# A change to a kernel

A Trainium2 kernel in Tile. Each change is traced through the code before it is run; then its result is given, and at the end why.

## The inputs

From the reference program:

~~~python
kernel_name = 'mk_seq_preln_d1_jaxref_r4_48d2ce'
~~~

The reference program's inputs, by name, type and shape:

~~~text
L0_attn_x: float32 [4, 2048, 256]
L0_attn_ln_w: float32 [256]
L0_attn_ln_b: float32 [256]
L0_attn_W_in: float32 [256, 1024]
L0_attn_conv_w: float32 [512, 1, 4]
L0_attn_conv_b: float32 [512]
L0_attn_W_xproj: float32 [512, 144]
L0_attn_W_dt: float32 [16, 512]
L0_attn_b_dt: float32 [512]
L0_attn_A_log: float32 [512, 64]
L0_attn_D: float32 [512]
L0_attn_W_out: float32 [512, 256]
L0_ffn_w_gate: int32 [768, 256]
L0_ffn_w_up: int32 [768, 256]
L0_ffn_w_down: int32 [256, 768]
~~~

## The kernel

This version passes the check below. Lines that stand in the diff are not repeated here, as marked.

~~~python
import numpy as np
from contextlib import ExitStack
import concourse.bass as bass
import concourse.tile as tile
import concourse.bacc as _bacc
from concourse import mybir
from concourse.bass_utils import run_bass_kernel_spmd
from concourse.masks import make_identity
from concourse._compat import with_exitstack
F32 = mybir.dt.float32
BF16 = mybir.dt.bfloat16
I32 = mybir.dt.int32
AF = mybir.ActivationFunctionType
ALU = mybir.AluOpType
PSUM = bass.MemoryType.PSUM
DRAM = bass.MemoryType.DRAM
P = 128
T = 512
DM = 256
DI = 512
NS = 64
# ... lines 22 to 60 stand in the diff
    def w4(name):
        return wk.tile([P, 2, T], F32, tag="w4", name=name, bufs=3)
    def w2(name):
        return wk.tile([P, T], F32, tag="w2", name=name, bufs=4)
    def w1(name):
        return wk.tile([P, T], BF16, tag="w1", name=name, bufs=3)
    def small(name, n):
        return wk.tile([P, n], F32, tag="sm%d" % n, name=name, bufs=4)
    ident = cp.tile([P, P], F32, tag="ident", name="ident")
    make_identity(nc, ident)
    eps = cp.tile([P, 1], F32, tag="eps", name="eps")
    nc.vector.memset(eps, EPS)
    ring = cp.tile([P, NSLOT, 8, T], F32, tag="ring", name="ring")
    win = cp.tile([P, 2, 2 * DI], F32, tag="win", name="win")
    nc.sync.dma_start(win, W_in.rearrange("(k p) n -> p k n", p=P))
    wx = cp.tile([P, 4, 16], F32, tag="wx", name="wx")
    wxp = cp.tile([P, 4, 32], F32, tag="wxp", name="wxp")
    wbc = cp.tile([P, 4, 128], F32, tag="wbc", name="wbc")
    wxv = W_xproj.rearrange("(k p) n -> p k n", p=P)
    nc.sync.dma_start(wx, wxv[:, :, 0:16])
    nc.sync.dma_start(wbc, wxv[:, :, 16:144])
    nc.vector.memset(wxp, 0.0)
    nc.vector.tensor_copy(wxp[:, :, 0:16], wx)
    wdt = cp.tile([P, DI], F32, tag="wdt", name="wdt")
    nc.vector.memset(wdt, 0.0)
    for k in range(4):
        nc.sync.dma_start(wdt[32 * k : 32 * k + 16, :], W_dt)
    wout = cp.tile([P, 4, DM], F32, tag="wout", name="wout")
    nc.sync.dma_start(wout, W_out.rearrange("(k p) n -> p k n", p=P))
    cw = cp.tile([P, 4, 4], F32, tag="cw", name="cw")
    nc.sync.dma_start(cw, conv_w.rearrange("(k p) o t -> p k (o t)", p=P))
    cb = cp.tile([P, 4], F32, tag="cb", name="cb")
    nc.sync.dma_start(cb, conv_b.rearrange("(k p) -> p k", p=P))
    bdt = cp.tile([P, 4], F32, tag="bdt", name="bdt")
    nc.sync.dma_start(bdt, b_dt.rearrange("(k p) -> p k", p=P))
    dd = cp.tile([P, 4], F32, tag="dd", name="dd")
    nc.sync.dma_start(dd, Dp.rearrange("(k p) -> p k", p=P))
    lnw = cp.tile([P, 2], F32, tag="lnw", name="lnw")
    nc.sync.dma_start(lnw, ln_w.rearrange("(k p) -> p k", p=P))
    lnb = cp.tile([P, 2], F32, tag="lnb", name="lnb")
    nc.sync.dma_start(lnb, ln_b.rearrange("(k p) -> p k", p=P))
    selb = cp.tile([96, 16, P], BF16, tag="selb", name="selb")
    sv = sel.rearrange("k p m -> k (p m)")
    for h in range(4):
        st = w2("selst%d" % h)
        nc.sync.dma_start(st[0:96, :], sv[:, h * T : (h + 1) * T])
# ... lines 107 to 114 stand in the diff
    nc.sync.dma_start(
        al.rearrange("p (k n) -> p k n", k=4), A_log.rearrange("(k p) n -> p k n", p=P)
    )
    al2 = w2("al2")[:, 0:256]
    al2v = al2.rearrange("p (j d n) -> p j d n", d=2, j=2)
    nc.vector.tensor_copy(al2v, alv)
    pa = dense_ps("pa")
    for j in range(2):
        nc.tensor.transpose(pa[:, j * P : (j + 1) * P], al2[:, j * P : (j + 1) * P], ident)
    a2f = a2.rearrange("p j n -> p (j n)")
    nc.scalar.activation(a2f, pa[:, 0:256], AF.Exp)
    nc.vector.tensor_scalar(a2f, a2f, -1.0, None, ALU.mult)
    wgu = cp.tile([P, 2, 2 * HID], F32, tag="wgu", name="wgu")
    wd = cp.tile([P, 6, DM], F32, tag="wd", name="wd")
    for m, src in enumerate((w_gate, w_up)):
        for k in range(6):
            ti = wk.tile([P, DM], I32, tag="w2", name="wi%d_%d" % (m, k), bufs=4)
            nc.sync.dma_start(ti, src[k * P : (k + 1) * P, :])
            tf = w2("wf%d_%d" % (m, k))[:, 0:DM]
            nc.vector.tensor_scalar(tf, ti, 1.0 / 127.0, None, ALU.mult)
            pw = dense_ps("pw%d_%d" % (m, k))
            for c in range(2):
                nc.tensor.transpose(
                    pw[:, c * P : (c + 1) * P], tf[:, c * P : (c + 1) * P], ident
                )
            nc.scalar.copy(
                wgu[:, :, m * HID + k * P : m * HID + (k + 1) * P],
                pw[:, 0:256].rearrange("p (c m) -> p c m", c=2),
            )
    for c in range(2):
        for k3 in range(3):
            ti = wk.tile([P, DM], I32, tag="w2", name="wdi%d_%d" % (c, k3), bufs=4)
            nc.sync.dma_start(
                ti, w_down[c * P : (c + 1) * P, k3 * DM : (k3 + 1) * DM]
            )
            tf = w2("wdf%d_%d" % (c, k3))[:, 0:DM]
            nc.vector.tensor_scalar(tf, ti, 1.0 / 127.0, None, ALU.mult)
            pw = dense_ps("pwd%d_%d" % (c, k3))
            for j in range(2):
                nc.tensor.transpose(
                    pw[:, j * P : (j + 1) * P], tf[:, j * P : (j + 1) * P], ident
                )
            nc.scalar.copy(
                wd[:, k3 * 2 : k3 * 2 + 2, c * P : (c + 1) * P],
                pw[:, 0:256].rearrange("p (j m) -> p j m", j=2),
            )
    cz = cp.tile([P, 64, 32], F32, tag="cz", name="cz")
    nc.vector.memset(cz.rearrange("p a b -> p (a b)"), 0.0)
    carry = cp.tile([P, 256], F32, tag="carry", name="carry")
    ctail = cp.tile([P, 4, 3], F32, tag="ctail", name="ctail")
    def layer_stats(src, name):
        mv = wk.tile([P, 4, 2], F32, tag="mv", name="mv" + name, bufs=2)
        for s in range(4):
# ... lines 168 to 409 stand in the diff
        x1 = as_tok(w4("x1" + nm_))
        nc.sync.dma_start(x1, F["rsum"])
        for h in range(2):
            po = dense_ps("po%s_%d" % (nm_, h))
            for s2 in range(2):
                s = h * 2 + s2
                for k in range(4):
                    nc.tensor.matmul(
                        po[:, s2 * DM : (s2 + 1) * DM],
                        y2[:, k, s * P : (s + 1) * P],
                        wout[:, k, :],
# ... lines 421 to 526 stand in the diff
    L0_ffn_w_gate, L0_ffn_w_up, L0_ffn_w_down,
):
    arrays = [
        L0_attn_x, L0_attn_ln_w, L0_attn_ln_b, L0_attn_W_in, L0_attn_conv_w, L0_attn_conv_b,
        L0_attn_W_xproj, L0_attn_W_dt, L0_attn_b_dt, L0_attn_A_log, L0_attn_D, L0_attn_W_out,
        L0_ffn_w_gate, L0_ffn_w_up, L0_ffn_w_down,
    ]
    arrays = [np.ascontiguousarray(a) for a in arrays] + list(layout_constants())
    nc = _bacc.Bacc("TRN2", target_bir_lowering=False, num_devices=1)
    aps = []
    ins = {}
    for i, a in enumerate(arrays):
        name = "in%d" % i
        aps.append(
            nc.dram_tensor(name, a.shape, mybir.dt.from_np(a.dtype), kind="ExternalInput").ap()
        )
        ins[name] = a
    o = nc.dram_tensor("out", L0_attn_x.shape, F32, kind="ExternalOutput").ap()
    with tile.TileContext(nc) as tc:
        mamba_ffn_kernel(tc, *aps, o)
    r = run_bass_kernel_spmd(nc, [ins], core_ids=[0])
    return r.results[0]["out"]
~~~

## The check

Each version is built for the chip and then run in the instruction-level simulator with its race detector on. The run must end, and the outputs must be finite and agree with the reference within bounds. A version can fail by a data race, a semaphore race, a deadlock, NaN or inf, wrong values, a read of memory that it has not written, or a refusal by the build. The simulator fills memory that was never written with NaN and refuses most reads of bytes that still belong to an earlier tile. Tile gives a tile its slot at its first write; tiles of one tag take their slots in the order in which the code first writes them, while other ready work may be reordered; a deadlock over slots is found when the kernel is built.

## Change 1, to the kernel above

~~~diff
--- before.py
+++ after.py
@@ -22,39 +22,47 @@
 HID = 768
 EPS = 1e-5
 NSLOT = 6
-DVE_SHARE = 1
+DVE_PAIRS = 3
+LA = 3
 def layout_constants():
     sel = np.zeros((96, 16, 128), np.float32)
     for s in range(3):
         for d in range(2):
             for p in range(16):
                 sel[s * 32 + d * 16 + p, p, d * 64 : (d + 1) * 64] = 1.0
-    ext = np.zeros((128, 8, 128), np.float32)
+    ext = np.zeros((128, 8, 32), np.float32)
+    perm = np.zeros((128, 128), np.float32)
     for cg in range(4):
         for i in range(2):
             for t in range(8):
                 for d in range(2):
-                    k = cg * 32 + i * 16 + 2 * t + d
-                    ext[k, t, d * 64 + (cg * 2 + i) * 8 + t] = 1.0
-    return sel, ext
+                    c = (t % 2) * 16 + d * 8 + cg * 2 + i
+                    ext[cg * 32 + i * 16 + 2 * t + d, t, c] = 1.0
+                    perm[(t // 2) * 32 + c, d * 64 + (cg * 2 + i) * 8 + t] = 1.0
+    return sel, ext, perm
 @with_exitstack
 def mamba_ffn_kernel(
     ctx: ExitStack,
     tc: tile.TileContext,
     x, ln_w, ln_b, W_in, conv_w, conv_b, W_xproj, W_dt, b_dt, A_log, Dp, W_out,
-    w_gate, w_up, w_down, sel, ext, out,
+    w_gate, w_up, w_down, sel, ext, perm, out,
 ):
     nc = tc.nc
     B, L, _ = x.shape
     NQ = L // T
     cp = ctx.enter_context(tc.tile_pool(name="cp", bufs=1))
     wk = ctx.enter_context(tc.tile_pool(name="wk", bufs=1))
-    pd = ctx.enter_context(tc.tile_pool(name="pd", bufs=2, space=PSUM))
-    pe = ctx.enter_context(tc.tile_pool(name="pe", bufs=3, space=PSUM))
+    pd = ctx.enter_context(tc.tile_pool(name="pd", bufs=1, space=PSUM))
+    pe = ctx.enter_context(tc.tile_pool(name="pe", bufs=4, space=PSUM))
     pc = ctx.enter_context(tc.tile_pool(name="pc", bufs=2, space=PSUM))
     px = ctx.enter_context(tc.tile_pool(name="px", bufs=1, space=PSUM))
     dr = ctx.enter_context(tc.tile_pool(name="dr", bufs=2, space=DRAM))
+    hold = [None]
+    cur = [None]
+    def done():
+        hold[0] = None
     def dense_ps(name):
+        hold[0] = cur[0]
         return pd.tile([P, T], F32, tag="dense", name=name)
     def w8(name):
         return wk.tile([P, 4, T], F32, tag="w8", name=name, bufs=2)
@@ -107,8 +115,10 @@
         nc.vector.tensor_copy(
             selb.rearrange("k p m -> k (p m)")[:, h * T : (h + 1) * T], st[0:96, :]
         )
-    exs = cp.tile([P, 8, P], F32, tag="exs", name="exs")
+    exs = cp.tile([P, 8, 32], F32, tag="exs", name="exs")
     nc.sync.dma_start(exs, ext)
+    prm = cp.tile([P, P], F32, tag="prm", name="prm")
+    nc.sync.dma_start(prm, perm)
     a2 = cp.tile([P, 2, P], F32, tag="a2", name="a2")
     al = w2("al")[:, 0:256]
     alv = al.rearrange("p (d j n) -> p j d n", d=2, j=2)
@@ -168,242 +178,217 @@
             st = wk.tile([P, 6], F32, tag="bst", name="st%s%d" % (name, s), bufs=4)
             nc.vector.bn_stats(st, src[:, s, :])
             nc.vector.bn_aggr(mv[:, s, :], st)
+        return mv
+    def layer_scale(mv, name):
+        ve = small("ve" + name, 4)
+        nc.vector.tensor_scalar(ve, mv[:, :, 1], EPS, None, ALU.add)
         rs = small("rs" + name, 4)
-        nc.scalar.activation(rs, mv[:, :, 1], AF.Ln, bias=eps)
+        nc.scalar.activation(rs, ve, AF.Ln)
         nc.scalar.activation(rs, rs, AF.Exp, scale=-0.5)
+        yield
+        t = small("nt" + name, 4)
+        nc.vector.tensor_tensor(t, rs, rs, ALU.mult)
+        nc.vector.scalar_tensor_tensor(t, t, -0.5, ve, ALU.mult, ALU.mult)
+        nc.vector.scalar_tensor_tensor(rs, t, 1.5, rs, ALU.add, ALU.mult)
         nm = small("nm" + name, 4)
         nc.vector.scalar_tensor_tensor(nm, mv[:, :, 0], -1.0, rs, ALU.mult, ALU.mult)
         return rs, nm
     def as_tok(t):
         return t.rearrange("p a t -> p (a t)").rearrange("p (s c) -> p s c", s=4)
-    def front(b, q, res):
-        nm_ = "%d_%d" % (b, q)
+    def normalise(dst, src, sc):
+        rs, nm = sc
+        for s in range(4):
+            nc.scalar.activation(
+                dst[:, s, :], src[:, s, :], AF.Identity, bias=nm[:, s : s + 1], scale=rs[:, s : s + 1]
+            )
+            if s == 1:
+                yield
+    def to_channels(src, c, name):
+        pt = dense_ps("pt%s_%d" % (name, c))
+        for s in range(4):
+            nc.tensor.transpose(pt[:, s * P : (s + 1) * P], src[:, s, c * P : (c + 1) * P], ident)
+        return pt
+    def front(F):
+        nm_, b, q = F["nm"], F["b"], F["q"]
         xt = as_tok(w4("x" + nm_))
         tok = x[b, q * T : (q + 1) * T, :].rearrange("(s p) c -> p s c", p=P)
         nc.sync.dma_start(xt, tok)
         yield
-        rs, nm = layer_stats(xt, "a" + nm_)
+        yield
+        yield
+        mv = layer_stats(xt, "a" + nm_)
+        sc = yield from layer_scale(mv, "a" + nm_)
         xn = as_tok(w4("xn" + nm_))
-        for s in range(4):
-            nc.scalar.activation(
-                xn[:, s, :], xt[:, s, :], AF.Identity, bias=nm[:, s : s + 1], scale=rs[:, s : s + 1]
-            )
-        yield
-        rs2, nm2 = layer_stats(xn, "b" + nm_)
+        yield
+        yield from normalise(xn, xt, sc)
+        yield
+        mv = layer_stats(xn, "b" + nm_)
+        sc = yield from layer_scale(mv, "b" + nm_)
         nc.vector.tensor_tensor(xt, xt, xn, ALU.add)
         rsum = dr.tile([P, 4, DM], F32, tag="rsum", name="rsum" + nm_)
         nc.sync.dma_start(rsum, xt)
-        for s in range(4):
-            nc.scalar.activation(
-                xn[:, s, :], xn[:, s, :], AF.Identity, bias=nm2[:, s : s + 1], scale=rs2[:, s : s + 1]
-            )
+        yield
+        yield from normalise(xn, xn, sc)
         yield
         xnT = w4("xnT" + nm_)
         for c in range(2):
-            pt = dense_ps("pt%s_%d" % (nm_, c))
-            for s in range(4):
-                nc.tensor.transpose(
-                    pt[:, s * P : (s + 1) * P], xn[:, s, c * P : (c + 1) * P], ident
-                )
+            pt = to_channels(xn, c, "f" + nm_)
+            yield
             nc.scalar.activation(
                 xnT[:, c, :], pt, AF.Identity, bias=lnb[:, c : c + 1], scale=lnw[:, c : c + 1]
             )
-        yield
+            done()
+            yield
+        def inproj(o, k):
+            pi = dense_ps("pi%s_%d" % (nm_, o // P + k))
+            for c in range(2):
+                nc.tensor.matmul(
+                    pi, win[:, c, o + k * P : o + (k + 1) * P], xnT[:, c, :],
+                    start=(c == 0), stop=(c == 1),
+                )
+            return pi
         u = w8("u" + nm_)
         for k in range(4):
-            pi = dense_ps("pi%s_%d" % (nm_, k))
-            for c in range(2):
-                nc.tensor.matmul(
-                    pi, win[:, c, k * P : (k + 1) * P], xnT[:, c, :], start=(c == 0), stop=(c == 1)
-                )
+            pi = inproj(0, k)
             xi = wk.tile([P, T + 3], F32, tag="xi", name="xi%s_%d" % (nm_, k), bufs=1)
             if q == 0:
                 nc.vector.memset(xi[:, 0:3], 0.0)
             else:
                 nc.vector.tensor_copy(xi[:, 0:3], ctail[:, k, :])
+            yield
+            yield
             nc.scalar.copy(xi[:, 3 : T + 3], pi)
             nc.scalar.activation(
                 u[:, k, :], pi, AF.Identity, bias=cb[:, k : k + 1], scale=cw[:, k, 3:4]
             )
+            done()
+            yield
             for j in range(3):
                 nc.vector.scalar_tensor_tensor(
                     u[:, k, :], xi[:, j : j + T], cw[:, k, j : j + 1], u[:, k, :], ALU.mult, ALU.add
                 )
             nc.vector.tensor_copy(ctail[:, k, :], xi[:, T : T + 3])
-            yield
-        for k in range(4):
-            nc.scalar.activation(u[:, k, :], u[:, k, :], AF.Silu)
+        szs = []
+        for h in range(2):
+            sz = w4("sz%s_%d" % (nm_, h))
+            szs.append(sz)
+            for k2 in range(2):
+                pz = inproj(DI, h * 2 + k2)
+                yield
+                yield
+                nc.scalar.copy(sz[:, k2, :], pz)
+                done()
+        nc.scalar.activation(u, u, AF.Silu)
+        for h in range(2):
+            nc.scalar.activation(szs[h], szs[h], AF.Silu)
         yield
         szd = dr.tile([P, 4, T], F32, tag="szd", name="szd" + nm_)
         qd = dr.tile([P, 4, T], F32, tag="qd", name="qd" + nm_)
-        for k in range(4):
-            pz = dense_ps("pz%s_%d" % (nm_, k))
-            for c in range(2):
-                nc.tensor.matmul(
-                    pz, win[:, c, DI + k * P : DI + (k + 1) * P], xnT[:, c, :],
-                    start=(c == 0), stop=(c == 1),
-                )
-            sz = w2("sz%s_%d" % (nm_, k))
-            nc.scalar.activation(sz, pz, AF.Silu)
-            nc.sync.dma_start(szd[:, k, :], sz)
-            qq = w2("qq%s_%d" % (nm_, k))
-            nc.vector.scalar_tensor_tensor(
-                qq, u[:, k, :], dd[:, k : k + 1], sz, ALU.mult, ALU.mult
-            )
-            nc.sync.dma_start(qd[:, k, :], qq)
-        yield
         pb = dense_ps("pb" + nm_)
         for k in range(4):
             nc.tensor.matmul(pb, wbc[:, k, :], u[:, k, :], start=(k == 0), stop=(k == 3))
+            if k == 1:
+                yield
         b2 = wk.tile([P, T], F32, tag="b2", name="b2" + nm_, bufs=2)
         c2 = wk.tile([P, T], F32, tag="c2", name="c2" + nm_, bufs=1)
+        yield
+        yield
         nc.scalar.copy(b2[0:64, :], pb[0:64, :])
         nc.scalar.copy(c2[64:128, :], pb[64:128, :])
+        done()
         nc.sync.dma_start(b2[64:128, :], b2[0:64, :])
         nc.sync.dma_start(c2[0:64, :], c2[64:128, :])
+        yield
         pdt = dense_ps("pdt" + nm_)
         for k in range(4):
             nc.tensor.matmul(
                 pdt[32 * k : 32 * k + 32, :], wxp[:, k, :], u[:, k, :], start=True, stop=True
             )
+        yield
         dtr = w2("dtr" + nm_)
         nc.scalar.copy(dtr, pdt)
+        done()
         yield
         dusc = dr.tile([DI, T], F32, tag="dusc", name="dusc" + nm_)
         dsc = dr.tile([3, DI, T], BF16, tag="dsc", name="dsc" + nm_)
         for k in range(4):
             pv = dense_ps("pv%s_%d" % (nm_, k))
             nc.tensor.matmul(pv, wdt[:, k * P : (k + 1) * P], dtr, start=True, stop=True)
+            yield
             e = w2("e%s_%d" % (nm_, k))
             nc.scalar.activation(e, pv, AF.Abs, bias=bdt[:, k : k + 1])
-            nc.scalar.activation(e, e, AF.Exp, scale=-1.0)
             r = w2("r%s_%d" % (nm_, k))
             nc.scalar.activation(r, pv, AF.Relu, bias=bdt[:, k : k + 1])
+            done()
+            nc.scalar.activation(e, e, AF.Exp, scale=-1.0)
+            yield
             w = w2("w%s_%d" % (nm_, k))
             nc.vector.tensor_scalar(w, e, 1.0, None, ALU.add)
             nc.vector.scalar_tensor_tensor(e, w, -1.0, e, ALU.add, ALU.subtract)
+            yield
             nc.scalar.activation(w, w, AF.Ln)
+            yield
             nc.vector.tensor_tensor(w, w, e, ALU.subtract)
             nc.vector.tensor_tensor(r, r, w, ALU.add)
+            yield
             hi = w1("hi%s_%d" % (nm_, k))
             nc.scalar.copy(hi, r)
+            nc.vector.tensor_tensor(w, r, u[:, k, :], ALU.mult)
+            nc.sync.dma_start(dusc[k * P : (k + 1) * P, :], w)
+            yield
             mid = w1("mid%s_%d" % (nm_, k))
             nc.vector.tensor_tensor(e, r, hi, ALU.subtract)
+            yield
             nc.scalar.copy(mid, e)
+            yield
             lo = w1("lo%s_%d" % (nm_, k))
             nc.vector.tensor_tensor(lo, e, mid, ALU.subtract)
-            nc.vector.tensor_tensor(w, r, u[:, k, :], ALU.mult)
-            nc.sync.dma_start(dusc[k * P : (k + 1) * P, :], w)
             for i, part in enumerate((hi, mid, lo)):
                 nc.sync.dma_start(dsc[i, k * P : (k + 1) * P, :], part)
-            yield
-        res.update(rsum=rsum, szd=szd, qd=qd, b2=b2, c2=c2, dusc=dusc, dsc=dsc)
-    state = {"slot": 0}
-    def load_group(g, F):
-        stk = wk.tile([96, T], BF16, tag="stk", name="stk%s_%d" % (F["nm"], g), bufs=2)
-        dv = F["dsc"].rearrange("s (d p) t -> s d p t", d=2)
-        nc.sync.dma_start(stk, dv[:, :, g * 16 : (g + 1) * 16, :])
-        duv = F["dusc"].rearrange("(d p) t -> d p t", d=2)
-        slots = []
-        for h in range(2):
-            sl = state["slot"]
-            state["slot"] = (sl + 1) % NSLOT
-            slots.append(sl)
-            for d in range(2):
-                src = duv[d, g * 16 + h * 8 : g * 16 + (h + 1) * 8, :].rearrange("p t -> (p t)")
+        F.update(b2=b2, c2=c2, dusc=dusc, dsc=dsc)
+        yield
+        for k in range(4):
+            qq = w2("qq%s_%d" % (nm_, k))
+            nc.vector.scalar_tensor_tensor(
+                qq, u[:, k, :], dd[:, k : k + 1], szs[k // 2][:, k % 2, :], ALU.mult, ALU.mult
+            )
+            nc.sync.dma_start(qd[:, k, :], qq)
+            if k % 2 == 1:
+                nc.sync.dma_start(szd[:, k - 1 : k + 1, :], szs[k // 2])
+            yield
+        F.update(rsum=rsum, szd=szd, qd=qd)
+    def y_half(F, hf):
+        nm_ = F["nm"]
+        if hf == 0:
+            F["y2"] = w8("y2" + nm_)
+        y2 = F["y2"]
+        for rh in range(2):
+            py = dense_ps("py%s_%d_%d" % (nm_, hf, rh))
+            for r in range(4):
+                nc.tensor.matmul(
+                    py[:, r * P : (r + 1) * P], F["yt"][:, rh * 4 + r, :], prm, start=True, stop=True
+                )
+            yv = y2.rearrange("p (d h) t -> p d h t", d=2)[:, :, hf, rh * 256 : (rh + 1) * 256]
+            yv4 = yv.rearrange("p d (r t) -> p d r t", r=4)
+            ld = []
+            for w, d_ in enumerate((F["szd"], F["qd"])):
+                t_ = wk.tile([P, T], F32, tag="yl", name="yl%s_%d_%d_%d" % (nm_, hf, rh, w), bufs=1)
                 nc.sync.dma_start(
-                    ring[d * 64 : (d + 1) * 64, sl].rearrange("p a t -> p (a t)"),
-                    src[None].to_broadcast([64, 8 * T]),
-                )
-        for h in range(2):
-            sl = slots[h]
-            n = DVE_SHARE if h == 1 else 0
-            b2 = F["b2"]
-            for a in range(0, 8 - n, 4):
-                m = min(4, 8 - n - a)
-                v = ring[:, sl, a : a + m, :]
-                nc.gpsimd.tensor_tensor(v, v, b2[:, None, :].to_broadcast([P, m, T]), ALU.mult)
-            if n:
-                v = ring[:, sl, 8 - n : 8, :]
-                nc.vector.tensor_tensor(v, v, b2[:, None, :].to_broadcast([P, n, T]), ALU.mult)
-        return stk, slots
-    def scan_group(g, F, stk, slots):
-        for p in range(16):
-            idx = g * 16 + p
-            pp = pe.tile([P, T], F32, tag="exp", name="pp%s_%d" % (F["nm"], idx))
-            nc.tensor.matmul(pp, selb[:, p, :], stk, start=True, stop=True)
-            nc.scalar.activation(pp, pp, AF.Exp, scale=a2f[:, idx : idx + 1])
-            v = ring[:, slots[p // 8], p % 8, :]
-            init = 0.0 if F["q"] == 0 else carry[:, idx : idx + 1]
-            nc.vector.tensor_tensor_scan(v, pp, v, init, ALU.mult, ALU.add)
-        nc.vector.tensor_copy(
-            carry[:, g * 16 : (g + 1) * 16].rearrange("p (s a) -> p s a", s=2),
-            ring[:, slots[0] : slots[0] + 2, :, T - 1],
-        )
-    def contract_group(g, F, slots):
-        hv = ring[:, slots[0] : slots[0] + 2].rearrange("p s a t -> p (s a) t")
-        if g % 4 == 0:
-            F["ex"] = px.tile([P, 4, 8, 16], F32, tag="ex", name="ex%s_%d" % (F["nm"], g))
-        ex = F["ex"]
-        for hb in range(2):
-            pm = pc.tile([P, 4, P], F32, tag="pm", name="pm%s_%d_%d" % (F["nm"], g, hb))
-            for r in range(4):
-                for k in range(8):
-                    cg, i = (k % 4), k // 4
-                    blk = (hb * 4 + r) * 8 + cg * 2 + i
-                    nc.tensor.matmul(
-                        pm[cg * 32 : cg * 32 + 32, r, :],
-                        cz[:, blk, :],
-                        hv[:, :, blk * 8 : blk * 8 + 8],
-                        start=(i == 0),
-                        stop=(i == 1),
+                    t_.rearrange("p (d t) -> p d t", d=2),
+                    d_.rearrange("p (d h) t -> p d h t", d=2)[:, :, hf, rh * 256 : (rh + 1) * 256],
+                )
+                for _ in range(5):
+                    yield
+                if w == 0:
+                    nc.vector.tensor_tensor(
+                        yv4,
+                        py.rearrange("p (r d t) -> p d r t", r=4, d=2),
+                        t_.rearrange("p (d r t) -> p d r t", d=2, r=4),
+                        ALU.mult,
                     )
-            mm = wk.tile([P, 4, 16, 8], F32, tag="mm", name="mm%s_%d_%d" % (F["nm"], g, hb), bufs=2)
-            nc.scalar.copy(mm.rearrange("p r a t -> p (r a t)"), pm.rearrange("p r m -> p (r m)"))
-            for j in range(8):
-                nc.tensor.matmul(
-                    ex[:, g % 4, hb * 4 : hb * 4 + 4, :],
-                    exs[:, j, :],
-                    mm[:, :, :, j],
-                    start=(j == 0),
-                    stop=(j == 7),
-                )
-        if g % 4 == 3:
-            if g % 8 == 3:
-                F["yt"] = wk.tile([P, 8, P], F32, tag="yt", name="yt%s_%d" % (F["nm"], g), bufs=1)
-            h4 = (g % 8) // 4
-            nc.scalar.copy(
-                F["yt"][:, :, h4 * 64 : (h4 + 1) * 64].rearrange("p r (g a) -> p g r a", g=4), ex
-            )
-        if g % 8 == 7:
-            hf = g // 8
-            if hf == 0:
-                F["y2"] = w8("y2" + F["nm"])
-            y2 = F["y2"]
-            for rh in range(2):
-                py = dense_ps("py%s_%d_%d" % (F["nm"], hf, rh))
-                for r in range(4):
-                    nc.tensor.transpose(
-                        py[:, r * P : (r + 1) * P], F["yt"][:, rh * 4 + r, :], ident
-                    )
-                sz = w2("szl%s_%d_%d" % (F["nm"], hf, rh))
-                qq = w2("ql%s_%d_%d" % (F["nm"], hf, rh))
-                for t_, d_ in ((sz, F["szd"]), (qq, F["qd"])):
-                    nc.sync.dma_start(
-                        t_.rearrange("p (d t) -> p d t", d=2),
-                        d_.rearrange("p (d h) t -> p d h t", d=2)[:, :, hf, rh * 256 : (rh + 1) * 256],
-                    )
-                yv = y2.rearrange("p (d h) t -> p d h t", d=2)[:, :, hf, rh * 256 : (rh + 1) * 256]
-                yv4 = yv.rearrange("p d (r t) -> p d r t", r=4)
-                nc.vector.tensor_tensor(
-                    yv4,
-                    py.rearrange("p (r d t) -> p d r t", r=4, d=2),
-                    sz.rearrange("p (d r t) -> p d r t", d=2, r=4),
-                    ALU.mult,
-                )
-                nc.vector.tensor_tensor(
-                    yv, yv, qq.rearrange("p (d t) -> p d t", d=2), ALU.add
-                )
+                    done()
+                else:
+                    nc.vector.tensor_tensor(yv, yv, t_.rearrange("p (d t) -> p d t", d=2), ALU.add)
     def back(F):
         nm_ = F["nm"]
         y2 = F["y2"]
@@ -421,106 +406,244 @@
                         start=(k == 0),
                         stop=(k == 3),
                     )
+                    if k == 1:
+                        yield
+                yield
+            yield
             xv = x1[:, h * 2 : h * 2 + 2, :]
             nc.vector.tensor_tensor(xv, xv, po.rearrange("p (s c) -> p s c", s=2), ALU.add)
-            yield
-        rs, nm = layer_stats(x1, "c" + nm_)
+            done()
+        mv = layer_stats(x1, "c" + nm_)
+        sc = yield from layer_scale(mv, "c" + nm_)
         xn = as_tok(w4("x1n" + nm_))
-        for s in range(4):
-            nc.scalar.activation(
-                xn[:, s, :], x1[:, s, :], AF.Identity, bias=nm[:, s : s + 1], scale=rs[:, s : s + 1]
-            )
+        yield
+        yield from normalise(xn, x1, sc)
         yield
         xT = w4("x1T" + nm_)
         for c in range(2):
-            pt = dense_ps("pt1%s_%d" % (nm_, c))
-            for s in range(4):
-                nc.tensor.transpose(
-                    pt[:, s * P : (s + 1) * P], xn[:, s, c * P : (c + 1) * P], ident
-                )
+            pt = to_channels(xn, c, "b" + nm_)
+            yield
             nc.scalar.copy(xT[:, c, :], pt)
-        yield
+            done()
+            yield
         hma = w8("hma" + nm_)
         hmb = w4("hmb" + nm_)
-        for k in range(6):
-            pg = dense_ps("pg%s_%d" % (nm_, k))
+        hms = [hma[:, k, :] for k in range(4)] + [hmb[:, k, :] for k in range(2)]
+        def gate_up(o, k):
+            pg = dense_ps("pg%s_%d_%d" % (nm_, o, k))
             for c in range(2):
                 nc.tensor.matmul(
-                    pg, wgu[:, c, k * P : (k + 1) * P], xT[:, c, :], start=(c == 0), stop=(c == 1)
-                )
-            sg = w2("sg%s_%d" % (nm_, k))
-            nc.scalar.activation(sg, pg, AF.Silu)
-            pu = dense_ps("pu%s_%d" % (nm_, k))
-            for c in range(2):
-                nc.tensor.matmul(
-                    pu, wgu[:, c, HID + k * P : HID + (k + 1) * P], xT[:, c, :],
+                    pg, wgu[:, c, o + k * P : o + (k + 1) * P], xT[:, c, :],
                     start=(c == 0), stop=(c == 1),
                 )
-            hm = hma[:, k, :] if k < 4 else hmb[:, k - 4, :]
-            nc.vector.tensor_tensor(hm, sg, pu, ALU.mult)
-            yield
+            return pg
+        for k in range(6):
+            pg = gate_up(0, k)
+            yield
+            yield
+            nc.scalar.copy(hms[k], pg)
+            done()
+        nc.scalar.activation(hma, hma, AF.Silu)
+        nc.scalar.activation(hmb, hmb, AF.Silu)
+        for k in range(6):
+            pu = gate_up(HID, k)
+            yield
+            yield
+            nc.vector.tensor_tensor(hms[k], hms[k], pu, ALU.mult)
+            done()
         tok = out[F["b"], F["q"] * T : (F["q"] + 1) * T, :].rearrange("(s p) c -> p s c", p=P)
         for h in range(2):
             po = dense_ps("pf%s_%d" % (nm_, h))
             for s2 in range(2):
                 s = h * 2 + s2
                 for k in range(6):
-                    hm = hma[:, k] if k < 4 else hmb[:, k - 4]
                     nc.tensor.matmul(
                         po[:, s2 * DM : (s2 + 1) * DM],
-                        hm[:, s * P : (s + 1) * P],
+                        hms[k][:, s * P : (s + 1) * P],
                         wd[:, k, :],
                         start=(k == 0),
                         stop=(k == 5),
                     )
+                    if k % 2 == 1:
+                        yield
+            yield
             xv = x1[:, h * 2 : h * 2 + 2, :]
             nc.vector.tensor_tensor(xv, xv, po.rearrange("p (s c) -> p s c", s=2), ALU.add)
-            yield
+            done()
         nc.sync.dma_start(tok, x1)
+        yield
     def fill_cz(F):
         c2v = F["c2"].rearrange("p (k i t) -> p k i t", i=2, t=8)
         czv = cz.rearrange("p (k i) (j t d) -> p k i j t d", i=2, j=2, d=2)
         for d in range(2):
             for i in range(2):
-                eng = nc.vector
-                eng.tensor_copy(
+                nc.vector.tensor_copy(
                     czv[d * 64 : (d + 1) * 64, :, i, i, :, d],
                     c2v[d * 64 : (d + 1) * 64, :, i, :],
                 )
-    seq = [(b, q) for b in range(B) for q in range(NQ)]
-    def drain(gen):
-        for _ in gen:
-            pass
-    prev = None
-    F = {"nm": "0_0", "b": 0, "q": 0}
-    drain(front(0, 0, F))
-    for n, (b, q) in enumerate(seq):
-        nxt = None
-        gens = []
-        if prev is not None:
-            gens.append(back(prev))
-        if n + 1 < len(seq):
-            nb, nq = seq[n + 1]
-            nxt = {"nm": "%d_%d" % (nb, nq), "b": nb, "q": nq}
-            gens.append(front(nb, nq, nxt))
-        fill_cz(F)
-        pend = []
-        for g in range(16):
-            stk, slots = load_group(g, F)
-            scan_group(g, F, stk, slots)
-            contract_group(g, F, slots)
-            for _ in range(2):
-                while gens:
-                    try:
-                        next(gens[0])
-                        break
-                    except StopIteration:
-                        gens.pop(0)
-        for gen in gens:
-            drain(gen)
-        prev = F
-        F = nxt
-    drain(back(prev))
+    seq = []
+    for b in range(B):
+        for q in range(NQ):
+            seq.append({"nm": "%d_%d" % (b, q), "b": b, "q": q})
+    NG = len(seq) * 16
+    groups = {}
+    def place(G):
+        F, g = seq[G // 16], G % 16
+        s0 = (2 * G) % NSLOT
+        return F, g, s0
+    def load_group(G):
+        F, g, s0 = place(G)
+        stk = wk.tile([96, T], BF16, tag="stk", name="stk%d" % G, bufs=3)
+        dv = F["dsc"].rearrange("s (d p) t -> s d p t", d=2)
+        nc.sync.dma_start(stk, dv[:, :, g * 16 : (g + 1) * 16, :])
+        duv = F["dusc"].rearrange("(d p) t -> d p t", d=2)
+        for a in range(0, 16, 4):
+            src = duv[:, g * 16 + a : g * 16 + a + 4, :].rearrange("d p t -> d (p t)")
+            nc.sync.dma_start(
+                ring[:, s0 + a // 8, a % 8 : a % 8 + 4, :].rearrange("p a t -> p (a t)"),
+                src[:, None, :].to_broadcast([2, 64, 4 * T]),
+            )
+        groups[G] = stk
+    def mult(G, eng, a0, a1):
+        F, g, s0 = place(G)
+        a = a0
+        while a < a1:
+            m = min(4 - a % 4, a1 - a)
+            v = ring[:, s0 + a // 8, a % 8 : a % 8 + m, :]
+            eng.tensor_tensor(v, v, F["b2"][:, None, :].to_broadcast([P, m, T]), ALU.mult)
+            a += m
+    aps = {}
+    def delta_mm(i):
+        G, p = i // 16, i % 16
+        if G >= NG:
+            return
+        pp = pe.tile([P, T], F32, tag="exp", name="pp%d" % i)
+        nc.tensor.matmul(pp, selb[:, p, :], groups[G], start=True, stop=True)
+        aps[i] = pp
+    def exp_step(i):
+        G, p = i // 16, i % 16
+        if G >= NG:
+            return
+        idx = (G % 16) * 16 + p
+        nc.scalar.activation(aps[i], aps[i], AF.Exp, scale=a2f[:, idx : idx + 1])
+    def scan_step(i):
+        G, p = i // 16, i % 16
+        F, g, s0 = place(G)
+        idx = g * 16 + p
+        v = ring[:, s0 + p // 8, p % 8, :]
+        init = 0.0 if F["q"] == 0 else carry[:, idx : idx + 1]
+        nc.vector.tensor_tensor_scan(v, aps.pop(i), v, init, ALU.mult, ALU.add)
+    def carry_out(G):
+        F, g, s0 = place(G)
+        nc.vector.tensor_copy(
+            carry[:, g * 16 : (g + 1) * 16].rearrange("p (s a) -> p s a", s=2),
+            ring[:, s0 : s0 + 2, :, T - 1],
+        )
+    con = {}
+    def contract(G, step):
+        F, g, s0 = place(G)
+        hv = ring[:, s0 : s0 + 2].rearrange("p s a t -> p (s a) t")
+        if step == 0 and g == 0:
+            fill_cz(F)
+        if 1 <= step <= 8:
+            r8 = step - 1
+            hb, r = r8 // 4, r8 % 4
+            if r == 0:
+                con["pm%d" % hb] = pc.tile([P, 4, P], F32, tag="pm", name="pm%d_%d" % (G, hb))
+            pm = con["pm%d" % hb]
+            for k in range(8):
+                cg, i = k % 4, k // 4
+                blk = r8 * 8 + cg * 2 + i
+                nc.tensor.matmul(
+                    pm[cg * 32 : cg * 32 + 32, r, :], cz[:, blk, :], hv[:, :, blk * 8 : blk * 8 + 8],
+                    start=(i == 0), stop=(i == 1),
+                )
+        if step in (5, 9):
+            hb = (step - 5) // 4
+            if hb == 0:
+                con["mm"] = wk.tile([P, 8, 16, 8], F32, tag="mm", name="mm%d" % G, bufs=1)
+            nc.scalar.copy(
+                con["mm"][:, hb * 4 : hb * 4 + 4].rearrange("p r a t -> p (r a t)"),
+                con["pm%d" % hb].rearrange("p r m -> p (r m)"),
+            )
+        if step == 11:
+            if g % 4 == 0:
+                con["ex"] = px.tile([P, 4, 8, 16], F32, tag="ex", name="ex%d" % G)
+            for jl in range(2):
+                for jh in range(4):
+                    nc.tensor.matmul(
+                        con["ex"][jh * 32 : jh * 32 + 32, g % 4, :, :],
+                        exs[:, jh * 2 + jl, :],
+                        con["mm"][:, :, :, jh * 2 + jl],
+                        start=(jl == 0),
+                        stop=(jl == 1),
+                    )
+        if step == 13 and g % 4 == 3:
+            if g % 8 == 3:
+                F["yt"] = wk.tile([P, 8, P], F32, tag="yt", name="yt%d" % G, bufs=1)
+            h4 = (g % 8) // 4
+            nc.scalar.copy(
+                F["yt"][:, :, h4 * 64 : (h4 + 1) * 64].rearrange("p r (g a) -> p g r a", g=4),
+                con["ex"],
+            )
+        if step == 15 and g % 8 == 7:
+            work.insert(0, y_half(F, g // 8))
+            if g == 15:
+                work.append(back(F))
+                n = G // 16 + 2
+                if n < len(seq):
+                    work.append(front(seq[n]))
+    work = []
+    late = [0]
+    def dense_step():
+        while work:
+            if hold[0] is None or hold[0] not in work:
+                cur[0] = work[0]
+            else:
+                cur[0] = hold[0]
+            try:
+                next(cur[0])
+                return
+            except StopIteration:
+                work.remove(cur[0])
+    for _ in front(seq[0]):
+        pass
+    load_group(0)
+    load_group(1)
+    mult(0, nc.gpsimd, 0, 16)
+    for i in range(LA):
+        delta_mm(i)
+    exp_step(0)
+    for G in range(NG + 1):
+        if G == 0 and len(seq) > 1:
+            work.append(front(seq[1]))
+        for p in range(16):
+            i = G * 16 + p
+            if G < NG:
+                delta_mm(i + LA)
+                exp_step(i + 1)
+                scan_step(i)
+            if p == 15 and G < NG:
+                carry_out(G)
+            if G > 0:
+                contract(G - 1, p)
+            if p == 0 and G + 1 < NG:
+                mult(G + 1, nc.gpsimd, 0, 16 - DVE_PAIRS)
+            if p == 8 and G + 1 < NG:
+                mult(G + 1, nc.vector, 16 - DVE_PAIRS, 16)
+            if p == 9 and G + 2 < NG:
+                if (G + 2) % 16 == 0:
+                    while "dsc" not in seq[(G + 2) // 16]:
+                        late[0] += 1
+                        dense_step()
+                load_group(G + 2)
+            if p >= 9 or p < 2:
+                dense_step()
+            elif p % 2 == 0:
+                dense_step()
+    while work:
+        dense_step()
+    print("late", late)
 def kernel(
     L0_attn_x, L0_attn_ln_w, L0_attn_ln_b, L0_attn_W_in, L0_attn_conv_w, L0_attn_conv_b,
     L0_attn_W_xproj, L0_attn_W_dt, L0_attn_b_dt, L0_attn_A_log, L0_attn_D, L0_attn_W_out,
~~~

### Trace

1. Hunks in order.
   - Constants: `ext` becomes (128, 8, 32); `perm` (128, 128) is new; `LA = 3`, `DVE_PAIRS = 3`.
   - Pools: PSUM `pd` goes 2→1 and `pe` 3→4; `hold`, `cur` and `done` are new.
   - Setup: `exs` shrinks, and `prm` is loaded.
   - `layer_stats` is split: `layer_scale` gains a Newton step, and `normalise` and `to_channels` are generators or helpers.
   - `front`: more yields, `sz` moves to tag w4, `qq` moves to the end.
   - `y_half`: new, with tag `yl`, bufs=1.
   - `back`: gate results are copied into `hma`/`hmb`, then Silu is applied in place.
   - Main loop: rewritten as a software pipeline over G, with ring slots, `stk` bufs=3, `mm` bufs=1 and the `ex` bank.

2. Arguments. The host list holds 15 arrays plus 3 constants, so 18, then `o`. The signature counts 15 inputs, `sel, ext, perm`, and `out`. They match. The `exs` tile [P, 8, 32] matches `ext`.

3. PSUM space: 1 + 4 + 2 + 1 = 8 banks, exactly the 8 that the Trainium skill gives under PSUM.

4. SBUF space is tight, so bytes per partition.
   - `cp`: ring 98304, ident 512, win 8192, wx 256, wxp 512, wbc 2048, wdt 2048, wout 4096, selb 4096, exs 1024, prm 512, a2 1024, wgu 12288, wd 6144, cz 8192, carry 1024, so 150272. Eight small tiles padded to 32 bytes add 320: 150592.
   - `wk`: w8 16384, w4 12288, w2 8192, w1 3072, xi 2080, b2 4096, c2 2048, stk 3072, mm 4096, yt 4096, yl 2048, small tags 320, so 61792.
   - The total is 212384. The Trainium skill's SBUF page gives about 208 KiB usable. It fits by about 400 bytes. The growth over the passing code is only 512: exs and prm −2560, stk +1024, yl +2048.

5. Does one dense bank deadlock between interleaved generators? `dense_ps` sets `hold[0] = cur[0]`, and `dense_step` keeps running `hold[0]` until `done()`.
   - In `front`, pt, pi, pz, pb, pdt and pv each call `done()` after their last reader; pv does so after the Relu.
   - In `back`, po, pt, pg, pu and pf do the same; `y_half` calls it after the multiply that reads py.
   - So every new dense tile follows all accesses of the old one in code order. During setup and `front(seq[0])`, `cur[0]` is None and the uses are serial.

6. Exp bank ring. Before the loop, pp0 to pp2 exist. At i=0 `delta_mm(3)` takes the fourth bank, then `scan_step(0)` pops pp0. At i=1 `delta_mm(4)` needs pp0's bank, whose last reader is already issued. At p=13 of G, `delta_mm` needs `groups[G+1]`, loaded at G−1, p=9, or before the loop for G=0. Tile 2 of `stk` follows tiles 0 and 1, and load G+2 at p=9 needs the slot of G−1, last read at G−1, p=12.

7. Ring slots. `s0 = (2 * G) % NSLOT` gives 0, 2, 4, 0. `load_group(G+2)` at G, p=9 overwrites group G−1. `contract(G-1, step)` reads `hv` only in steps 1 to 8 and `carry_out(G-1)` ran earlier, so every reader precedes the write, and Tile adds the waits.
   The DMA destination is [128, 2048] against a source [2, 64, 2048]. The `stk` load already pairs [96, T] with a 4-D source of equal element count, and that form runs. Order is d then copy, which fills partitions 0–63 and 64–127 as before.

8. Does every scan read a multiplied slot? Group 0: `mult(0, nc.gpsimd, 0, 16)`. Later: GpSimd does 0..13 in pieces 4, 4, 4, 1; VectorE does 13..16 as m = min(4 − 1, 3) = 3, ring entries 5..8 of the second slot. All 16 are covered before the next group's scans. Both operands are SBUF, so GpSimd is legal.

9. Contraction. Step 5 allocates pm1, then copies pm0, whose four r values finished at step 4. Step 9 copies pm1 after step 8. Step 11 reads the whole `mm`; the next `mm` write comes at the next group's step 5.
   The `ex` matmuls run jl outer, jh inner, so four groups are open in one bank. Would one start flag clear another's bits? The Trainium skill's PSUM page says the clear covers bank × quadrant, and `jh * 32` puts each group in its own quadrant. Earlier g columns are complete, and data survives a bit clear.

10. Values. For t = 2·jh + jl, row cg·32+i·16+2t+d lands at partition (t//2)·32 + c. c = jl·16 + d·8 + cg·2 + i lies below 32, and is distinct for the two jl. `perm` sends that partition to d·64+(cg·2+i)·8+t, the old `ext` column. `matmul(py, yt, prm)` gives ytᵀ·prm, the former transpose plus this permutation. All 128 partitions of `ex` are written by the four jh. The result agrees.

11. `yt` has bufs=1. `y_half` for g=7 enters at G=8, p=15 at the front of `work`; it reads `yt` at its first step and about ten steps later. The next `yt` comes at G=12, p=13, some 50 dense steps on; a holder delays it by a few only. It closes in time. `yl` tiles are serial.

12. Slots of the work tags.
    - w4 in `front`: xnT, sz0, sz1 live together, with x and xn dead by then, so three. In `back`: x1, x1T and hmb, with x1n dead.
    - w2: dtr, e, r, w, four.
    - w8: u of the next sequence with y2. `back(F)` is appended behind the running `front`, and `front(seq[n])` behind `back`, so u and hma never overlap.
    - sm4: ve, rs, t, nm, four; the next call comes after `normalise`.
    - `y_half` uses none of w4, w2 or sm4.

13. Is anything of the next sequence used before it exists? Group 16 is loaded at G=14 after `while "dsc" not in seq[...]` steps the work until `F.update(b2=..., dsc=...)`. `mult(16)` at G=15 finds `b2`. `szd` follows a few steps later, long before its `y_half` at G=24.
    c2 has one slot: `fill_cz` for sequence 0 runs at G=1, p=0. Before that only 13 dense steps pass, and `front(seq[1])` needs over 25 to reach its c2 copy. For sequence 1, `fill_cz` is at G=17, p=0, and `front(seq[2])` waits behind `back`.
    cz is rewritten only after group 15's contraction. `b2` has two slots, and sequence 2's write falls after G=16.

14. Numerics. The Newton step is rs·(1.5 − 0.5·ve·rs²), correct. In-place Silu over `u`, `szs`, `hma` and `hmb` follows the writes of every slice. `w = r*u` moves before the mid and lo splits, and nothing but its own DMA into dusc reads w later. Each VectorE op with a PSUM input has exactly one.

15. Weighing. No fault is found. The riskiest new item is the single dense bank shared by interleaved generators, closed by `cur[0] = hold[0]`; next is the SBUF total, with about 400 bytes to spare. The forecast is that the version passes.

Verdict before the run: it passes the check (chance of passing: 83 in 100).

### Result

The version passed the check.

## Why change 1 passed

A near version deadlocked:

~~~text
DeadlockException: Deadlock detected!
Tile xi0_2_1_4694 (needed by I-4695, InstTensorCopy from kernel.py::257) is waiting for a slot of tag 'xi' of pool 'wk' (bufs=1); all of that tag's slots are held by xi0_2_0_4620.
Tile x1n0_0_3984 (needed by I-3996, InstActivation from kernel.py::201) is waiting for a slot of tag 'w4' of pool 'wk' (bufs=3); all of that tag's slots are held by x10_0_3800, xn0_2_3383, xnT0_2_3484.
Tile yl0_1_0_0_1_5099 (needed by I-5100, InstDMACopy from kernel.py::376) is waiting for a slot of tag 'yl' of pool 'wk' (bufs=1); all of that tag's slots are held by yl0_1_0_0_0_4995.
[cut]
~~~

From that version to this one:

~~~diff
--- before.py
+++ after.py
@@ -590,6 +590,10 @@
             work.insert(0, y_half(F, g // 8))
             if g == 15:
-                work.insert(1, back(F))
+                work.append(back(F))
+                n = G // 16 + 2
+                if n < len(seq):
+                    work.append(front(seq[n]))
     work = []
+    late = [0]
     def dense_step():
         while work:
@@ -612,6 +616,6 @@
     exp_step(0)
     for G in range(NG + 1):
-        if G % 16 == 0 and G // 16 + 1 < len(seq):
-            work.append(front(seq[G // 16 + 1]))
+        if G == 0 and len(seq) > 1:
+            work.append(front(seq[1]))
         for p in range(16):
             i = G * 16 + p
@@ -630,5 +634,6 @@
             if p == 9 and G + 2 < NG:
                 if (G + 2) % 16 == 0:
-                    while len(work) and "dsc" not in seq[(G + 2) // 16]:
+                    while "dsc" not in seq[(G + 2) // 16]:
+                        late[0] += 1
                         dense_step()
                 load_group(G + 2)
@@ -639,4 +644,5 @@
     while work:
         dense_step()
+    print("late", late)
 def kernel(
     L0_attn_x, L0_attn_ln_w, L0_attn_ln_b, L0_attn_W_in, L0_attn_conv_w, L0_attn_conv_b,
~~~

The likeliest break was tag `w4` (`bufs=3`), shared by `front` and `back`. Each needs up to three live tiles, so neither may start halfway through the other.

The lines that keep it right are `work.append(back(F))` followed by `work.append(front(seq[n]))`. `dense_step` runs `work[0]` to its end unless `hold[0]` names another generator. Only `y_half` is inserted in front, and it takes no `w4` tile.

The near version appended `front(seq[2])` at the top of G=16, before the loop over p. Twelve dense steps later, at p=15, it put `back` ahead of it with `work.insert(1, back(F))`. The message shows the result: `x1n0_0` waits while `x10_0`, `xn0_2` and `xnT0_2` hold all three slots.

The rest of that `front`, which still had to read `xn0_2` and `xnT0_2`, now stood behind `back` in code order. Its second transpose also shares the one dense bank with `back`, which likely closes the cycle. The `xi` and `yl` waits are likely consequences; the message is cut.

The rule: a tile's slot is freed only after its last access, read or write, and first writes of a tag follow code order, as the check above states. The changed `while` and the print do not bear on it.

On a chip. No chip run of this version is shown, and a pass in the simulator leaves that open.

The trace in hindsight. Step 12 decided it: `front` and `back` each fill the three `w4` slots, and "`back(F)` is appended behind the running `front`, and `front(seq[n])` behind `back`". It used the order for the w8 pair u and hma, but it keeps the `w4` sets apart as well, and the step notes that `y_half` takes no `w4`.

Step 15 ranked the single dense bank and the SBUF total above this queue order, which the near version's run shows to be the live risk. The sum of step 4 recounts to 212384. The pass settles the SBUF fit, the broadcast load of step 7 and the bank use of step 9 for the build and the simulator only.

To carry over. When interleaved generators share a tag whose slots each one can fill alone, check where each is inserted in the work queue: one placed ahead of a half-run other can wait for slots whose last readers come later in code order.
